# A change to a kernel

A Trainium2 kernel in raw Bass. Each change is traced through the code before it is run; then its result is given, and at the end why.

## The inputs

From the reference program:

~~~python
kernel_name = 'mk_flamingo_gated_d1_seqx_r8_c1d5ba'
~~~

The reference program's inputs, by name, type and shape:

~~~text
x: float32 [16, 128, 128]
ctx_768: float32 [16, 77, 96]
g_xattn: float32 [1]
g_ffn: float32 [1]
L0_xattn_Wq: float32 [128, 128]
L0_xattn_bq: float32 [128]
L0_xattn_Wkv: float32 [256, 96]
L0_xattn_bkv: float32 [256]
L0_xattn_Wo: float32 [128, 128]
L0_xattn_bo: float32 [128]
L0_ffn_Wg: float32 [4, 128, 4]
L0_ffn_bg: float32 [4, 4]
L0_ffn_W1: float32 [4, 128, 512]
L0_ffn_b1: float32 [4, 512]
L0_ffn_W2: float32 [4, 512, 128]
L0_ffn_b2: float32 [4, 128]
~~~

## The kernel

This version passes the check below. Parts that the changes do not touch are left out, as marked.

~~~python
from contextlib import ExitStack
import concourse.bass as bass
from concourse import mybir
P = 128
F32 = mybir.dt.float32
F32R = mybir.dt.float32r
BF16 = mybir.dt.bfloat16
ALU = mybir.AluOpType
ACT = mybir.ActivationFunctionType
AX = mybir.AxisListType
EPS = 1e-5
def flamingo_gated_block(
# ... lines 13 to 30 left out
):
    B, L, D = x.shape
    M, C = ctx_in.shape[1:]
    ROUNDS, _, E = Wg.shape
    F = W1.shape[2]
    H = 16
    DH = D // H
    SCALE = float(DH) ** -0.5
    HQ = 32 // DH
    NQ = P // 32
    N = B * L
    CH = 512
    NC = N // CH
    TC = CH // P
    NF = F // P
    STEPS = ROUNDS * NC
    HM = HQ * M
    PAIRS = STEPS // 2
    TP = 2 * TC
# ... lines 50 to 53 left out
    KC = 3
    RP = -(-HM // KC)
    rows_of = [min(RP, HM - RP * c) for c in range(KC)]
# ... lines 57 to 62 left out
    with ExitStack() as stack:
        def sb(name, shape, dt=F32):
            return stack.enter_context(nc.sbuf_tensor(name, shape, dt))
        def sem(name):
            return stack.enter_context(nc.semaphore(name))
        ps = stack.enter_context(nc.psum_tensor("ps", [P, 8, CH], F32))
        ident = sb("ident", [P, P])
        head_at = sb("head_at", [P, NQ, HQ])
        head_mask = sb("head_mask", [P, HQ])
        row_head = sb("row_head", [P, KC, HQ, DH])
        before = sb("before", [P, E, E])
        after = sb("after", [P, E, E])
        minus_half = sb("minus_half", [P, B])
        gates = sb("gates", [P, 2])
        tgates = sb("tgates", [P, 2])
        NCOL = E * NF + E + 3
        rows_in = sb("rows_in", [NCOL, P])
# ... lines 80 to 88 stand in the diff
        bg_row = sb("bg_row", [P, ROUNDS * E])
        wq_in = sb("wq_in", [P, D])
        wk_in = sb("wk_in", [P, C])
        wv_in = sb("wv_in", [P, C])
        wo_in = sb("wo_in", [P, D])
        wT = sb("wT", [P, 4, P])
# ... lines 95 to 99 left out
        w2_lo = sb("w2_lo", [P, E * NF * D], F32R)
        x_sb = sb("x_sb", [P, B, D])
        x1_sb = x_sb
        stats = sb("stats", [P, B, 6])
        mv = sb("mv", [P, B, 2])
        veps = sb("veps", [P, B])
# ... lines 106 to 113 stand in the diff
        cur = sb("cur", [P, N])
        x_lo = sb("x_lo", [P, NC, CH], F32R)
        x_hi = sb("x_hi", [P, NC, CH], F32R)
        lga = sb("lga", [P, TP, E])
# ... lines 118 to 127 left out
        cwT = sb("cwT", [TP * E, P])
        cwb_even = sb("cwb_even", [P, 2, E, CH])
        attention = ExitStack()
        def early(name, shape, dt=F32):
            return attention.enter_context(nc.sbuf_tensor(name, shape, dt))
        w1_in = early("w1_in", [P, E * F])
        w2_in = early("w2_in", [P, E * NF * D])
        ctx_sb = early("ctx_sb", [M, B, C])
        ctxT = early("ctxT", [C, B, 2, M])
        xnT = early("xnT", [P, 2, CH])
        kT = early("kT", [P, B * M])
        q_hi = early("q_hi", [P, 2, CH], F32R)
        q_lo = early("q_lo", [P, 2, CH], F32R)
# ... lines 141 to 147 stand in the diff
        contrib = sb("contrib", [P, 2, CH])
        g_sb = sb("g_sb", [P, NF, CH])
        h_hi = sb("h_hi", [P, 2, NF, CH], F32R)
        h_lo = sb("h_lo", [P, 2, NF, CH], F32R)
# ... lines 152 to 163 left out
        c_ready = sem("c_ready")
        headmask_ready = sem("headmask_ready")
        tg_ready = sem("tg_ready")
        fill_done = sem("fill_done")
# ... lines 168 to 174 left out
        bo_gated = sem("bo_gated")
        xadd_done = sem("xadd_done")
        job_mm = sem("job_mm")
        job_act = sem("job_act")
        job_dve = sem("job_dve")
        q_hi_done = sem("q_hi_done")
        k_stage = sem("k_stage")
# ... lines 182 to 192 stand in the diff
        wg_split = sem("wg_split")
        xt_done = sem("xt_done")
        cur_ready = sem("cur_ready")
        x_hi_done = sem("x_hi_done")
# ... lines 197 to 215 left out
        SC = 0
# ... lines 217 to 219 left out
        def acc(b):
            return ps[:, 6 + b % 2, :]
# ... lines 222 to 224 left out
        def job(key, reader, bank):
            jobs[key] = (len(jobs), reader, len(readers[reader]) + 1, bank, last_on.get(bank))
            readers[reader].append(key)
            last_on[bank] = key
        job("W", "act", 0)
        job("COLS", "act", 1)
        job(("CTX", 0), "act", 2)
        job(("K", 0), "act", 3)
# ... lines 233 to 253 stand in the diff
            job(key, reader, TB + turn[0] % 2)
            turn[0] += 1
        for b in range(B):
            first, second = between(b)
            next_job(("PT", b, 0), "act")
            for key, reader in first:
                next_job(key, reader)
            next_job(("PT", b, 1), "act")
# ... lines 262 to 267 stand in the diff
                eng.wait_ge(job_act, n)
            elif reader == "dve":
                eng.wait_ge(job_dve, n)
            elif reader == "router":
                eng.wait_ge(gate_step, 2)
            else:
                eng.wait_ge(cwT_moved, 1)
        def written(eng, key):
# ... lines 276 to 282 stand in the diff
            return bank(("CWT", 0))[0:TP * E, 0:P] if q == 0 else ps[0:TP * E, 7, 0:P]
        WP = E * F // 8
        W_AT = 4
        def router_at(u):
            q = u // (2 * E) + 1
            at = u % (2 * E)
# ... lines 289 to 299 left out
        def _(sp):
# ... lines 301 to 309 left out
            sp.dma_start(gates[:, 0:1], g_xattn.rearrange("(o a) -> o a", o=1).to_broadcast([P, 1])).then_inc(gates_ld, 16)
            sp.dma_start(gates[:, 1:2], g_ffn.rearrange("(o a) -> o a", o=1).to_broadcast([P, 1])).then_inc(gates_ld, 16)
            sp.dma_start(bo_in[:, :], bo.unsqueeze(0).to_broadcast([P, D])).then_inc(small_ld, 16)
            load_x(2)
            load_x(3)
            sp.dma_start(bg_row[:, :], bg.rearrange("r e -> (r e)").unsqueeze(0)
                          .to_broadcast([P, ROUNDS * E])).then_inc(moe_ld, 16)
# ... lines 317 to 321 left out
            def spread_weights(q):
# ... lines 323 to 326 left out
                sp.dma_start(cw_d[q % 2], cwT[:, :]).then_inc(cw_st, 16)
                sp.wait_ge(cw_st, 16 * (q + 1))
                for i in (2 * q, 2 * q + 1):
# ... lines 330 to 332 left out
                    sp.dma_start(cwb[c].rearrange("p e n -> p (e n)"),
                                 cw_d[q % 2].rearrange("(i r) p -> i (r p)", i=2)[i % 2].unsqueeze(0)
                                 .to_broadcast([P, E * CH])).then_inc(cwb_ld[c], 16)
# ... lines 336 to 343 left out
        def _(pool):
# ... lines 345 to 357 left out
            nc.gpsimd.affine_select(out=head_at[:, :, :], in_=head_at[:, :, :], compare_op=ALU.is_ge, fill=0.0,
                                    base=DH - 1, pattern=[[32, NQ], [DH, HQ]],
                                    channel_multiplier=-1).then_inc(c_ready, 1)
# ... lines 361 to 364 left out
            nc.gpsimd.affine_select(out=row_head[:, :, :, :], in_=row_head[:, :, :, :], compare_op=ALU.is_ge,
                                    fill=0.0, base=M - 1, pattern=[[-RP, KC], [M, HQ], [0, DH]],
                                    channel_multiplier=-1).then_inc(c_ready, 1)
            nc.gpsimd.affine_select(out=before[:, :, :], in_=before[:, :, :], compare_op=ALU.is_ge, fill=0.0,
                                    base=-1, pattern=[[1, E], [-1, E]], channel_multiplier=0).then_inc(c_ready, 1)
            nc.gpsimd.affine_select(out=after[:, :, :], in_=after[:, :, :], compare_op=ALU.is_ge, fill=0.0,
                                    base=-1, pattern=[[-1, E], [1, E]], channel_multiplier=0).then_inc(c_ready, 1)
            def rstd_of(norm, c):
                n, tt = LN.index((norm, c)) + 1, slice(TC * c, TC * (c + 1))
                pool.wait_ge(mv_ready, TC * n)
                nc.gpsimd.tensor_scalar(veps[:, tt], mv[:, tt, 1], EPS, None, ALU.add).then_inc(veps_ready, 1)
                pool.wait_ge(veps_ready, n)
                nc.gpsimd.tensor_tensor(rstd[:, tt], veps[:, tt], minus_half[:, tt], ALU.pow).then_inc(rstd_ready, 1)
            def normalise(norm, c):
                pool.wait_ge(rstd_ready, LN.index((norm, c)) + 1)
                if norm == 1:
                    written(pool, ("XN", c))
                for b in range(TC * c, TC * (c + 1)):
                    nc.gpsimd.tensor_scalar(xn[:, b, :], x_sb[:, b, :], mv[:, b, 0:1], rstd[:, b:b + 1],
                                            ALU.subtract, ALU.mult).then_inc(xn_ready, 1)
            headm = head_mask[:, :].unsqueeze(2).to_broadcast([P, HQ, M])
            def stage_k(b):
# ... lines 387 to 393 left out
                nc.gpsimd.tensor_tensor(k_f[:, :, :], kb, headm, ALU.mult).then_inc(k_stage, 1)
                nc.gpsimd.tensor_tensor(k_hi[:, s, :].rearrange("p (h m) -> p h m", m=M), kb, headm,
                                        ALU.mult).then_inc(k_stage, 1)
                pool.wait_ge(k_stage, 3 * b + 2)
                nc.gpsimd.tensor_tensor(k_lo[:, s, :], k_f[:, :, :].rearrange("p h m -> p (h m)"), k_hi[:, s, :].bitcast(F32),
                                        ALU.subtract).then_inc(k_stage, 1)
            def add_bias(b):
# ... lines 401 to 403 left out
                if b % TC == 0 and b > 0:
                    pool.wait_ge(xn_ready, TC * LN.index((0, b // TC)))
                nc.gpsimd.tensor_tensor(x_sb[:, b, :], x_sb[:, b, :], bo_row[:, :], ALU.add).then_inc(xadd_done, 1)
            def split_w(p):
                s = slice(p * WP, (p + 1) * WP)
                pool.wait_ge(w_hi, 2 * p + 2)
                nc.gpsimd.tensor_tensor(w1_lo[:, s], w1_in[:, s], w1_hi[:, s].bitcast(F32),
                                        ALU.subtract).then_inc(w_split, 1)
                nc.gpsimd.tensor_tensor(w2_lo[:, s], w2_in[:, s], w2_hi[:, s].bitcast(F32),
                                        ALU.subtract).then_inc(w_split, 1)
            rstd_of(0, 0)
            rstd_of(0, 1)
            pool.wait_ge(headmask_ready, 1)
            stage_k(0)
            stage_k(1)
            normalise(0, 1)
            pool.wait_ge(small_ld, 16)
# ... lines 421 to 435 stand in the diff
            rstd_of(1, NC - 1)
            normalise(1, NC - 1)
        @block.scalar
        def _(act):
            act.dma_start(rows_in[0:E * NF, :], b1.rearrange("e (k p) -> (e k) p", p=P)).then_inc(rows_ld, 16)
            act.dma_start(rows_in[E * NF:E * NF + E, :], b2).then_inc(rows_ld, 16)
            act.dma_start(rows_in[NCOL - 3:NCOL - 2, :], bq.unsqueeze(0)).then_inc(rows_ld, 16)
            for t in range(2):
                act.dma_start(rows_in[NCOL - 2 + t:NCOL - 1 + t, :].rearrange("o (h d) -> o h d", h=H),
                              bkv_v[t].unsqueeze(0)).then_inc(rows_ld, 16)
            for c in range(NC):
# ... lines 447 to 456 stand in the diff
                nc.scalar.activation(ctxT[:, TC * c:TC * (c + 1), :, :],
                                     bank(("CTX", c))[0:C, 0:TC * M].rearrange("p (b m) -> p b m", b=TC)
                                     .unsqueeze(2).to_broadcast([C, TC, 2, M]), ACT.Copy).then_inc(job_act, 1)
            def move_k(c):
                written(act, ("K", c))
                if c == 0:
                    moved(act, "COLS")
                nc.scalar.activation(kT[:, TC * M * c:TC * M * (c + 1)], bank(("K", c))[:, 0:TC * M],
                                     ACT.Identity, bias=bk_c[:, 0:1]).then_inc(job_act, 1)
            def move_xn(c):
                written(act, ("XN", c))
                if c >= 2:
                    written(act, ("Q", c - 2))
                nc.scalar.activation(xnT[:, c % 2, :], bank(("XN", c)), ACT.Copy).then_inc(job_act, 1)
            def stage_q(c):
                written(act, ("Q", c))
# ... lines 473 to 486 stand in the diff
                    act.wait_ge(pv_done, b)
# ... lines 488 to 493 stand in the diff
                    act.wait_ge(moe_ld, 16 * 4)
                nc.scalar.activation(w1_hi[:, w], w1_in[:, w], ACT.Copy).then_inc(w_hi, 1)
                nc.scalar.activation(w2_hi[:, w], w2_in[:, w], ACT.Copy).then_inc(w_hi, 1)
            def move_cur(c):
                if c < NC - 1:
                    written(act, ("XT", c))
                    nc.scalar.activation(cur[:, CH * c:CH * (c + 1)], bank(("XT", c)), ACT.Copy).then_inc(job_act, 1)
                else:
                    act.wait_ge(xt_done, 1)
                    nc.scalar.activation(cur[:, CH * c:CH * (c + 1)], ps[:, 7, :], ACT.Copy).then_inc(cur_ready, 1)
# ... lines 504 to 506 left out
            def move_cwT(q):
# ... lines 508 to 512 left out
                nc.scalar.activation(cwT[:, :], CWT(q), ACT.Copy).then_inc(cwT_moved, 1)
            move_ctx(0)
            move_k(0)
            move_xn(0)
            stage_q(0)
            act.wait_ge(gates_ld, 32)
# ... lines 519 to 546 stand in the diff
                if u >= 1:
                    act.wait_ge(lo_done, NF * (u - 1) + k + 1)
                e = u % E
                nc.scalar.activation(g_sb[:, k, :], ps[:, k, :], ACT.Gelu_apprx_tanh,
                                     bias=b1_c[:, e * NF + k:e * NF + k + 1]).then_inc(gelu_done, 1)
            def high(u, k):
                act.wait_ge(gelu_done, NF * u + k + 1)
                if u >= 2:
                    act.wait_ge(y_done, u - 1)
                nc.scalar.activation(h_hi[:, u % 2, k, :], g_sb[:, k, :], ACT.Copy).then_inc(hi_done, 1)
            def hidden(u):
                gelu(u, 0)
                gelu(u, 1)
                high(u, 0)
                gelu(u, 2)
                high(u, 1)
# ... lines 563 to 573 stand in the diff
                    gate(q)
                if at_move:
                    move_cwT(q)
        @block.vector
        def _(dve):
            nc.vector.memset(v_st[:, :, :, :, :, :], 0.0).then_inc(fill_done, 1)
            def moments(norm, c):
# ... lines 581 to 585 left out
                    nc.vector.bn_stats(stats[:, b, :], x_sb[:, b, :]).then_inc(bn_step, 1)
                dve.wait_ge(bn_step, TC * (LN.index((norm, c)) + 1))
                for b in range(TC * c, TC * (c + 1)):
# ... lines 589 to 595 stand in the diff
                written(dve, ("V", c, k))
                if c >= 2:
                    dve.wait_ge(pv_done, TC * (c - 1))
                n = rows_of[k]
                nc.vector.tensor_tensor(
                    v_st[0:n, c % 2, k, :, :, DH * k:DH * k + PW].rearrange("p b q w -> p (b q) w"),
# ... lines 602 to 626 stand in the diff
                nc.vector.scalar_tensor_tensor(out=x1_sb[:, b, :], in0=acc(b)[:, 2 * L:2 * L + D],
                                               scalar=tgates[:, 0:1], in1=x_sb[:, b, :],
                                               op0=ALU.mult, op1=ALU.add).then_inc(x1_done, 1)
            def split_x(i):
                c = i % NC
                if i < NC - 1:
                    moved(dve, ("XT", c))
                elif i == NC - 1:
                    dve.wait_ge(cur_ready, 1)
                else:
                    dve.wait_ge(added, E * (i - NC) + E)
                    dve.wait_ge(w1_done, E * NF * (i - NC + 1))
                cc = cur[:, c * CH:(c + 1) * CH]
                nc.vector.tensor_copy(x_hi[:, c, :], cc).then_inc(x_hi_done, 1)
                dve.wait_ge(x_hi_done, i + 1)
                nc.vector.tensor_tensor(x_lo[:, c, :], cc, x_hi[:, c, :].bitcast(F32),
                                        ALU.subtract).then_inc(x_split, 1)
            def low(u, k):
                dve.wait_ge(hi_done, NF * u + k + 1)
                if u >= 2:
                    dve.wait_ge(y_done, u - 1)
                nc.vector.tensor_tensor(h_lo[:, u % 2, k, :], g_sb[:, k, :],
                                        h_hi[:, u % 2, k, :].bitcast(F32), ALU.subtract).then_inc(lo_done, 1)
            def share(u):
# ... lines 651 to 655 left out
                nc.vector.scalar_tensor_tensor(out=contrib[:, u % 2, :], in0=ps[:, YB + u % 2, :],
                                               scalar=b2_c[:, e:e + 1], in1=cwb[i % NC][:, e, :],
                                               op0=ALU.add, op1=ALU.mult).then_inc(y_read, 1)
            def add_share(u):
# ... lines 660 to 664 left out
                nc.vector.tensor_tensor(cc, cc, contrib[:, u % 2, :], ALU.add).then_inc(added, 1)
            def router(q):
# ... lines 667 to 706 left out
            def weights(q):
                dve.wait_ge(th_done, q + 1)
                nc.vector.tensor_scalar(wgt[:, :, :], th[:, :, :], 0.5, 0.5, ALU.mult,
                                        ALU.add).then_inc(wgt_done, 1)
# ... lines 711 to 720 left out
            def finish(c):
                dve.wait_ge(fin_mm, c + 1)
                nc.vector.scalar_tensor_tensor(
                    out=out_sb[:, TC * c:TC * (c + 1), :], in0=ps[:, FIN[c], :].rearrange("p (b d) -> p b d", b=TC),
                    scalar=tgates[:, 1:2], in1=x1_sb[:, TC * c:TC * (c + 1), :],
                    op0=ALU.mult, op1=ALU.add).then_inc(fin_done, 1)
            moments(0, 0)
            dve.wait_ge(c_ready, 3)
            nc.vector.tensor_reduce(head_mask[:, :], head_at[:, :, :].rearrange("p q h -> p h q"), AX.X,
                                    ALU.add).then_inc(headmask_ready, 1)
            dve.wait_ge(rstd_ready, 1)
            for b in range(TC):
                nc.vector.tensor_scalar(xn[:, b, :], x_sb[:, b, :], mv[:, b, 0:1], rstd[:, b:b + 1],
                                        ALU.subtract, ALU.mult).then_inc(xn_first, 1)
# ... lines 735 to 790 stand in the diff
                if u + 1 < UNITS:
                    low(u + 1, 0)
                if u >= 1:
# ... lines 794 to 797 left out
                if u + 1 < UNITS:
                    low(u + 1, 1)
                if u % E == 0 and E <= u < UNITS - (NC - 1) * E:
                    split_x(i - 1 + NC)
# ... lines 802 to 808 stand in the diff
                if at_weights:
                    weights(q)
                share(u)
# ... lines 812 to 816 left out
        def _(pe):
            mm = nc.tensor.matmul
            tr = nc.tensor.transpose
# ... lines 820 to 823 left out
            pe.wait_ge(c_ready, 1)
# ... lines 825 to 828 left out
            tr(bank("W")[:, 3 * P:4 * P], wo_in[:, :], ident[:, :]).then_inc(job_mm, 1)
            pe.wait_ge(rows_ld, 16 * 5)
            tr(bank("COLS")[:, 0:NCOL], rows_in[:, :], ident[0:NCOL, 0:NCOL]).then_inc(job_mm, 1)
# ... lines 832 to 838 left out
            def project_k(c):
                key = ("K", c)
                claim(key)
                moved(pe, ("CTX", c))
                mm(bank(key)[:, 0:TC * M].rearrange("p (b m) -> p b m", b=TC), wT[0:C, 1, :],
                   ctxT[:, TC * c:TC * (c + 1), 0, :], start=True, stop=True).then_inc(job_mm, 1)
            def transpose_xn(c):
                key = ("XN", c)
                claim(key)
                if c == 0:
                    pe.wait_ge(xn_first, TC)
                else:
                    pe.wait_ge(xn_ready, TC * LN.index((0, c)))
                for t in range(TC):
                    m = tr(bank(key)[:, t * L:(t + 1) * L], xn[:, TC * c + t, :], ident[:, :])
                m.then_inc(job_mm, 1)
            def project_q(c):
                key = ("Q", c)
                claim(key)
                moved(pe, ("XN", c))
                mm(bank(key), wT[:, 0, :], xnT[:, c % 2, :], start=True, stop=True).then_inc(job_mm, 1)
            def project_v(c, k):
                key = ("V", c, k)
                claim(key)
                n = rows_of[k]
                for t in range(TC):
                    m = mm(bank(key)[0:n, t * NQ * PW:(t + 1) * NQ * PW].rearrange("p (q w) -> p q w", q=NQ),
                           ctxT[:, TC * c + t, :, :].rearrange("p i m -> p (i m)")[:, lead[k]:lead[k] + n],
                           wT[0:C, 2, :].rearrange("p (q w) -> p q w", q=NQ)[:, :, DH * k:DH * k + PW],
                           start=True, stop=True)
                m.then_inc(job_mm, 1)
            passes = ((q_hi, k_hi), (q_hi, k_lo), (q_lo, k_hi))
            def scores(b, half):
                c, at = b // TC, slice(b % TC * L, b % TC * L + L)
                if half == 0:
# ... lines 874 to 880 stand in the diff
                        t = mm(ps[:, SC + q, 0:HM], qs[rows, c % 2, at], ks[rows, b % 2, :],
                               start=n == 0, stop=n == len(passes) - 1)
                t.then_inc(scores_done, 1)
            def transpose_probs(b, g):
                key = ("PT", b, g)
                claim(key)
                pe.wait_ge(exp_done, 2 * b + (1 if g == 0 else 2))
                for k in range(PG):
                    q, c = (PG * g + k) // KC, (PG * g + k) % KC
                    n, at = rows_of[c], q * HM + RP * c
                    t = tr(bank(key)[0:n, k * L:(k + 1) * L], prob[:, b % 2, at:at + n], ident[:, :])
                t.then_inc(job_mm, 1)
            def weigh_values(b):
                c = b // TC
                moved(pe, ("PT", b, 2))
                moved(pe, ("V", c, 2))
                if b == 0:
                    moved(pe, "BO")
                if b >= 2:
                    pe.wait_ge(x1_done, b - 1)
# ... lines 901 to 914 stand in the diff
            def transpose_x(c):
                if c < NC - 1:
                    claim(("XT", c))
                    into = bank(("XT", c))
                else:
                    into = ps[:, 7, :]
                pe.wait_ge(xn_ready, TC * LN.index((1, c)))
                for t in range(TC):
                    m = tr(into[:, t * L:(t + 1) * L], xn[:, TC * c + t, :], ident[:, :])
                m.then_inc(job_mm if c < NC - 1 else xt_done, 1)
            def logits(q):
# ... lines 926 to 933 left out
                for t in range(TP):
                    o = LG(q)[:, t * 2 * E:(t + 1) * 2 * E]
                    c, at = 2 * q % NC + t // TC, slice(t % TC * P, t % TC * P + P)
# ... lines 937 to 939 left out
            def transpose_weights(q):
                if q == 0:
                    claim(("CWT", 0))
                pe.wait_ge(cw_ready, q + 1)
                if q >= 1:
                    pe.wait_ge(cwT_moved, q)
                tr(CWT(q), cw[:, :, :, :].rearrange("p i e t -> p (i e t)"),
                   ident[:, :]).then_inc(job_mm if q == 0 else cwT_done, 1)
            def up(u):
# ... lines 949 to 951 left out
                for k in range(NF):
# ... lines 953 to 957 left out
                    mm(ps[:, k, :], w1_lo[:, w], x_hi[:, c, :], start=False, stop=True).then_inc(w1_done, 1)
# ... lines 959 to 981 left out
            project_k(0)
            transpose_xn(0)
            project_q(0)
            pe.wait_ge(bv_wide, 1)
            mm(bank("BO")[:, 0:D], bv_w[:, :], wT[:, 3, :], start=True, stop=True).then_inc(job_mm, 1)
# ... lines 987 to 992 stand in the diff
                    scores(b + 1, 0)
# ... lines 994 to 1036 stand in the diff
                if u + 1 < UNITS:
# ... lines 1038 to 1046 stand in the diff
                    logits(q)
                if at_transpose:
                    transpose_weights(q)
                if u % E == 1 and i > STEPS - NC:
# ... lines 1051 to 1055 left out
def kernel(**inputs):
# ... lines 1057 to 1062 left out
    for name in _INS:
        a = _np.ascontiguousarray(inputs[name])
        arrays[f"in_{name}_dram"] = a
        args.append(nc.dram_tensor(f"in_{name}_dram", a.shape, _mybir.dt.from_np(a.dtype), kind="ExternalInput").ap())
    x = inputs["x"]
    args.append(nc.dram_tensor("out_0_dram", x.shape, _mybir.dt.float32, kind="ExternalOutput").ap())
# ... lines 1069 to 1071 left out
~~~

## The check

Each version is built for the chip and then run in the instruction-level simulator with its race detector on. The run must end, and the outputs must be finite and agree with the reference within bounds. A version can fail by a data race, a semaphore race, a deadlock, NaN or inf, wrong values, a read of memory that it has not written, or a refusal by the build. The simulator fills memory that was never written with NaN and refuses most reads of bytes that still belong to an earlier tile.

## Change 1, to the kernel above

~~~diff
--- before.py
+++ after.py
@@ -80,9 +80,9 @@
         cols = sb("cols", [P, NCOL])
         b1_c = cols[:, 0:E * NF]
         b2_c = cols[:, E * NF:E * NF + E]
-        bq_c = cols[:, NCOL - 3:NCOL - 2]
         bk_c = cols[:, NCOL - 2:NCOL - 1]
         bv_c = cols[:, NCOL - 1:NCOL]
+        bq_s = sb("bq_s", [P, 1])
         bv_w = sb("bv_w", [P, D])
         bo_in = sb("bo_in", [P, D])
         bo_row = sb("bo_row", [P, D])
@@ -106,8 +106,11 @@
         rstd = sb("rstd", [P, B])
         xn = sb("xn", [P, B, D])
         out_sb = xn
-        mx = sb("mx", [P, H])
-        rT_sb = sb("rT_sb", [P, L])
+        least = sb("least", [P, 2, H])
+        den = sb("den", [P, H])
+        rden = sb("rden", [P, H])
+        rden_w = sb("rden_w", [P, 2, D])
+        rT_sb = sb("rT_sb", [P, 2, L])
         oT_sb = sb("oT_sb", [P, 2, L])
         v_st = sb("v_st", [P, 2, KC, TC, NQ, 32])
         probT = sb("probT", [P, NQ * KC, L])
@@ -141,7 +144,6 @@
         k_f = early("k_f", [P, HQ, M])
         k_hi = early("k_hi", [P, 2, HM], F32R)
         k_lo = early("k_lo", [P, 2, HM], F32R)
-        shifted = early("shifted", [P, NQ, HM])
         prob = early("prob", [P, 2, NQ * HM])
         attention.close()
         cwb_odd = sb("cwb_odd", [P, 2, E, CH])
@@ -182,11 +184,14 @@
         w_hi = sem("w_hi")
         w_split = sem("w_split")
         scores_done = sem("scores_done")
-        mx_done = sem("mx_done")
-        sub_done = sem("sub_done")
+        least_done = sem("least_done")
         exp_done = sem("exp_done")
         pv_done = sem("pv_done")
-        rec_done = sem("rec_done")
+        den_done = sem("den_done")
+        rden_done = sem("rden_done")
+        rw_done = sem("rw_done")
+        rT_done = sem("rT_done")
+        rT_moved = sem("rT_moved")
         oT_ready = sem("oT_ready")
         wo_done = sem("wo_done")
         x1_done = sem("x1_done")
@@ -233,21 +238,20 @@
         job(("XN", 0), "act", 4)
         job(("Q", 0), "dve", 5)
         job("BO", "dve", 6)
+        job(("V", 0, 0), "dve", 7)
+        job(("V", 0, 1), "dve", 4)
+        job(("V", 0, 2), "dve", 5)
+        XT_AT = (8, 12)
         def between(b):
             c, r = b // TC + 1, b % TC
             first, second = [], []
-            if b == 0:
-                first.append((("V", 0, 0), "dve"))
-                second += [(("V", 0, 1), "dve"), (("V", 0, 2), "dve")]
             if c < NC:
-                first += [[(("CTX", c), "act")], [(("K", c), "act")], [(("Q", c), "dve")], [(("V", c, 1), "dve")]][r]
-                second += [[], [(("XN", c), "act")], [(("V", c, 0), "dve")], [(("V", c, 2), "dve")]][r]
-            if r == TC - 1 and c >= 2:
-                second.append((("XT", c - 2), "act"))
-            if b == B - 3:
+                first += [[(("CTX", c), "act")], [(("XN", c), "act")], [(("V", c, 0), "dve")], [(("V", c, 2), "dve")]][r]
+                second += [[(("K", c), "act")], [(("Q", c), "dve")], [(("V", c, 1), "dve")], []][r]
+            if b in XT_AT:
+                second.append((("XT", XT_AT.index(b)), "act"))
+            if b == B - 2:
                 second.append((("LG", 0), "router"))
-            if b == B - 1:
-                second.append((("CWT", 0), "cwT"))
             return first, second
         turn = [0]
         def next_job(key, reader):
@@ -262,6 +266,8 @@
             next_job(("PT", b, 2), "act")
             for key, reader in second:
                 next_job(key, reader)
+        next_job(("CWT", 0), "cwT")
+        next_job(("XT", 2), "act")
         def moved(eng, key):
             reader, n = jobs[key][1:3]
             if reader == "act":
@@ -276,7 +282,8 @@
             eng.wait_ge(job_mm, jobs[key][0] + 1)
         def bank(key):
             return ps[:, jobs[key][3], :]
-        LN = [(0, 0), (0, 1), (0, 2), (1, 0), (0, 3), (1, 1), (1, 2), (1, 3)]
+        LN = [(0, 0), (0, 1), (0, 2), (0, 3), (1, 0), (1, 1), (1, 2), (1, 3)]
+        POOL_LN = {4: (0, 2), 6: (0, 3), 7: (1, 0), 11: (1, 1), 15: (1, 2)}
         def LG(q):
             return bank(("LG", 0))[:, 0:TP * 2 * E] if q == 0 else ps[:, 6, 0:TP * 2 * E]
         def CWT(q):
@@ -421,15 +428,11 @@
             pool.wait_ge(tg_ready, 1)
             nc.gpsimd.tensor_scalar(bo_in[:, :], bo_in[:, :], tgates[:, 0:1], None, ALU.mult).then_inc(bo_gated, 1)
             for b in range(B):
-                c, r = b // TC, b % TC
-                if r == 0 and 2 <= c + 1 < NC:
-                    rstd_of(0, c + 1)
-                    normalise(0, c + 1)
-                if r == 2 and 1 <= c:
-                    rstd_of(1, c - 1)
-                    normalise(1, c - 1)
                 if b + 2 < B:
                     stage_k(b + 2)
+                if b in POOL_LN:
+                    rstd_of(*POOL_LN[b])
+                    normalise(*POOL_LN[b])
                 add_bias(b)
                 if W_AT <= b < W_AT + 8:
                     split_w(b - W_AT)
@@ -447,10 +450,11 @@
                 act.dma_start(ctx_sb[:, TC * c:TC * c + TC, :],
                               ctx_in.rearrange("b m c -> m b c")[:, TC * c:TC * c + TC, :]).then_inc(ctx_ld[c], 16)
             written(act, "W")
-            nc.scalar.activation(wT[:, 0, :], bank("W")[:, 0:P], ACT.Copy)
+            nc.scalar.activation(wT[:, 0, :], bank("W")[:, 0:P], ACT.Copy, scale=-SCALE)
             nc.scalar.activation(wT[0:C, 1:3, :], bank("W")[0:C, P:3 * P].rearrange("p (a b) -> p a b", a=2), ACT.Copy)
             nc.scalar.activation(wT[:, 3, :], bank("W")[:, 3 * P:4 * P], ACT.Copy).then_inc(job_act, 1)
             written(act, "COLS")
+            nc.scalar.activation(bq_s[:, :], bank("COLS")[:, NCOL - 3:NCOL - 2], ACT.Copy, scale=-SCALE)
             nc.scalar.activation(cols[:, :], bank("COLS")[:, 0:NCOL], ACT.Copy).then_inc(job_act, 1)
             def move_ctx(c):
                 written(act, ("CTX", c))
@@ -473,14 +477,17 @@
                 if c >= 2:
                     act.wait_ge(scores_done, 2 * TC * (c - 1))
                 nc.scalar.activation(q_hi[:, c % 2, :], bank(("Q", c)), ACT.Identity,
-                                     bias=bq_c[:, 0:1]).then_inc(q_hi_done, 1)
+                                     bias=bq_s[:, 0:1]).then_inc(q_hi_done, 1)
             def exponentials(b, half):
-                at = slice(half * 2 * HM, (half + 1) * 2 * HM)
-                act.wait_ge(sub_done, 2 * b + half + 1)
+                act.wait_ge(least_done, 2 * b + half + 1)
                 if b >= 2 and half == 0:
                     written(act, ("PT", b - 2, 2))
-                nc.scalar.activation(prob[:, b % 2, at], shifted[:, :, :].rearrange("p q n -> p (q n)")[:, at],
-                                     ACT.Exp, scale=SCALE).then_inc(exp_done, 1)
+                    act.wait_ge(den_done, b - 1)
+                for h in range(2 * HQ * half, 2 * HQ * (half + 1)):
+                    q, j = h // HQ, h % HQ
+                    t = nc.scalar.activation(prob[:, b % 2, h * M:(h + 1) * M], ps[:, SC + q, j * M:(j + 1) * M],
+                                             ACT.Exp, scale=-1.0, bias=least[:, b % 2, h:h + 1])
+                t.then_inc(exp_done, 1)
             def move_pt(b, g):
                 written(act, ("PT", b, g))
                 if b >= 1:
@@ -488,6 +495,17 @@
                 nc.scalar.activation(probT[0:RP, PG * g:PG * (g + 1), :],
                                      bank(("PT", b, g))[0:RP, :].rearrange("p (c l) -> p c l", l=L),
                                      ACT.Copy).then_inc(job_act, 1)
+            def widen_rden(b):
+                act.wait_ge(rden_done, b + 1)
+                if b >= 2:
+                    act.wait_ge(rT_done, b - 1)
+                nc.scalar.activation(rden_w[:, b % 2, :].rearrange("p (h d) -> p h d", h=H),
+                                     rden[:, :].unsqueeze(2).to_broadcast([P, H, DH]), ACT.Copy).then_inc(rw_done, 1)
+            def move_rT(b):
+                act.wait_ge(rT_done, b + 1)
+                if b >= 2:
+                    act.wait_ge(oT_ready, b - 1)
+                nc.scalar.activation(rT_sb[:, b % 2, :], acc(b)[:, L:2 * L], ACT.Copy).then_inc(rT_moved, 1)
             def split_w(p):
                 w = slice(p * WP, (p + 1) * WP)
                 if p == 0:
@@ -519,28 +537,38 @@
             nc.scalar.activation(tgates[:, :], gates[:, :], ACT.Tanh).then_inc(tg_ready, 1)
             act.wait_ge(c_ready, 1)
             nc.scalar.activation(bv_w[:, :], ident[:, :], ACT.Identity, scale=0.0, bias=bv_c[:, 0:1]).then_inc(bv_wide, 1)
+            exponentials(0, 0)
+            exponentials(0, 1)
             for b in range(B):
                 c, r = b // TC + 1, b % TC
-                exponentials(b, 0)
                 move_pt(b, 0)
+                if b >= 1:
+                    widen_rden(b - 1)
+                if b + 1 < B:
+                    exponentials(b + 1, 0)
                 if c < NC:
                     if r == 0:
                         move_ctx(c)
                     if r == 1:
-                        move_k(c)
-                    if r == 2:
-                        stage_q(c)
-                exponentials(b, 1)
+                        move_xn(c)
                 move_pt(b, 1)
                 move_pt(b, 2)
-                if c < NC and r == 1:
-                    move_xn(c)
-                if r == TC - 1 and c >= 2:
-                    move_cur(c - 2)
+                if b >= 1:
+                    move_rT(b - 1)
+                if b + 1 < B:
+                    exponentials(b + 1, 1)
+                if c < NC:
+                    if r == 0:
+                        move_k(c)
+                    if r == 1:
+                        stage_q(c)
+                if b in XT_AT:
+                    move_cur(XT_AT.index(b))
                 if W_AT <= b < W_AT + 8:
                     split_w(b - W_AT)
-                if b == B - 2:
+                if b == 15:
                     gate(0)
+            widen_rden(B - 1)
             move_cwT(0)
             def gelu(u, k):
                 act.wait_ge(w1_done, NF * u + k + 1)
@@ -563,11 +591,20 @@
                 gelu(u, 3)
                 high(u, 2)
                 high(u, 3)
-            hidden(0)
+            gelu(0, 0)
+            move_rT(B - 1)
+            gelu(0, 1)
+            high(0, 0)
+            gelu(0, 2)
+            high(0, 1)
+            gelu(0, 3)
+            high(0, 2)
+            high(0, 3)
+            move_cur(2)
             for u in range(UNITS):
                 if u + 1 < UNITS:
                     hidden(u + 1)
-                if u == 2:
+                if u == 3:
                     move_cur(NC - 1)
                 q, _, _, at_gate, _, at_move = router_at(u)
                 if at_gate:
@@ -589,7 +626,7 @@
                     nc.vector.bn_aggr(mv[:, b, :], stats[:, b, :]).then_inc(mv_ready, 1)
             def low_q(c):
                 dve.wait_ge(q_hi_done, c + 1)
-                nc.vector.scalar_tensor_tensor(out=q_lo[:, c % 2, :], in0=bank(("Q", c)), scalar=bq_c[:, 0:1],
+                nc.vector.scalar_tensor_tensor(out=q_lo[:, c % 2, :], in0=bank(("Q", c)), scalar=bq_s[:, 0:1],
                                                in1=q_hi[:, c % 2, :].bitcast(F32),
                                                op0=ALU.add, op1=ALU.subtract).then_inc(job_dve, 1)
             def stage_v(c, k):
@@ -602,25 +639,27 @@
                     bank(("V", c, k))[0:n, 0:TC * NQ * PW].rearrange("p (b w) -> p b w", w=PW),
                     row_head[0:n, k, k:k + 2, :].rearrange("p h d -> p (h d)").unsqueeze(1)
                     .to_broadcast([n, TC * NQ, PW]), ALU.mult).then_inc(job_dve, 1)
-            mx_v = mx[:, :].rearrange("p (q h) -> p q h", q=NQ)
-            def shift(b, half):
+            def smallest(b, half):
                 two = slice(2 * half, 2 * half + 2)
                 scores = ps[:, SC + 2 * half:SC + 2 * half + 2, 0:HM].rearrange("p q (h m) -> p q h m", m=M)
                 dve.wait_ge(scores_done, 2 * b + half + 1)
-                nc.vector.tensor_reduce(mx_v[:, two, :], scores, AX.X, ALU.max).then_inc(mx_done, 1)
-                dve.wait_ge(mx_done, 2 * b + half + 1)
+                if b >= 2:
+                    dve.wait_ge(exp_done, 2 * b - 2)
+                nc.vector.tensor_reduce(least[:, b % 2, :].rearrange("p (q h) -> p q h", q=NQ)[:, two, :], scores, AX.X,
+                                        ALU.min).then_inc(least_done, 1)
+            def denominators(b):
+                dve.wait_ge(exp_done, 2 * b + 2)
+                nc.vector.tensor_reduce(den[:, :], prob[:, b % 2, :].rearrange("p (h m) -> p h m", m=M), AX.X,
+                                        ALU.add).then_inc(den_done, 1)
+                dve.wait_ge(den_done, b + 1)
                 if b >= 1:
-                    dve.wait_ge(exp_done, 2 * b + half - 1)
-                nc.vector.tensor_tensor(shifted[:, two, :].rearrange("p q (h m) -> p q h m", m=M), scores,
-                                        mx_v[:, two, :].unsqueeze(3).to_broadcast([P, 2, HQ, M]),
-                                        ALU.subtract).then_inc(sub_done, 1)
+                    dve.wait_ge(rw_done, b)
+                nc.vector.reciprocal(rden[:, :], den[:, :]).then_inc(rden_done, 1)
             def normalise_o(b):
-                dve.wait_ge(pv_done, b + 1)
-                nc.vector.reciprocal(rT_sb[:, :], acc(b)[:, L:2 * L]).then_inc(rec_done, 1)
-                dve.wait_ge(rec_done, b + 1)
+                dve.wait_ge(rT_moved, b + 1)
                 if b >= 2:
                     dve.wait_ge(wo_done, b - 1)
-                nc.vector.tensor_tensor(oT_sb[:, b % 2, :], acc(b)[:, 0:L], rT_sb[:, :], ALU.mult).then_inc(oT_ready, 1)
+                nc.vector.tensor_tensor(oT_sb[:, b % 2, :], acc(b)[:, 0:L], rT_sb[:, b % 2, :], ALU.mult).then_inc(oT_ready, 1)
             def add_residual(b):
                 dve.wait_ge(wo_done, b + 1)
                 dve.wait_ge(xadd_done, b + 1)
@@ -735,56 +774,59 @@
             moments(0, 1)
             moved(dve, "COLS")
             low_q(0)
+            smallest(0, 0)
+            smallest(0, 1)
+            written(dve, "BO")
+            dve.wait_ge(bo_gated, 1)
+            nc.vector.scalar_tensor_tensor(out=bo_row[:, :], in0=bank("BO")[:, 0:D], scalar=tgates[:, 0:1],
+                                           in1=bo_in[:, :], op0=ALU.mult, op1=ALU.add).then_inc(job_dve, 1)
+            dve.wait_ge(fill_done, 1)
+            dve.wait_ge(c_ready, 5)
+            for k in range(KC):
+                stage_v(0, k)
             for b in range(B):
                 c, r = b // TC + 1, b % TC
-                shift(b, 0)
+                if b + 1 < B:
+                    smallest(b + 1, 0)
+                denominators(b)
+                if b + 1 < B:
+                    smallest(b + 1, 1)
                 if b >= 2:
                     add_residual(b - 2)
-                if b == 0:
-                    written(dve, "BO")
-                    dve.wait_ge(bo_gated, 1)
-                    nc.vector.scalar_tensor_tensor(out=bo_row[:, :], in0=bank("BO")[:, 0:D], scalar=tgates[:, 0:1],
-                                                   in1=bo_in[:, :], op0=ALU.mult, op1=ALU.add).then_inc(job_dve, 1)
-                    dve.wait_ge(fill_done, 1)
-                    dve.wait_ge(c_ready, 5)
-                    stage_v(0, 0)
-                if c < NC and r == 2:
-                    low_q(c)
-                if c < NC and r == 3:
-                    stage_v(c, 1)
-                shift(b, 1)
                 if b >= 1:
                     normalise_o(b - 1)
-                if b == 0:
-                    stage_v(0, 1)
-                    stage_v(0, 2)
-                if c < NC and r == 2:
-                    stage_v(c, 0)
-                if c < NC and r == 3:
-                    stage_v(c, 2)
-                if r == 3 and 1 <= c < NC - 1:
+                if c < NC:
+                    if r == 2:
+                        low_q(c)
+                        stage_v(c, 0)
+                    if r == 3:
+                        stage_v(c, 1)
+                        stage_v(c, 2)
+                if r == 2 and 1 <= c < NC - 1:
                     moments(0, c + 1)
-                if r == 1 and c >= 2:
+                if r == 2 and c >= 2:
                     moments(1, c - 2)
-                if r == 0 and c >= 3:
-                    split_x(c - 3)
+                if b == 9:
+                    split_x(0)
+                if b == 13:
+                    split_x(1)
+                if b == 14:
+                    router(0)
+                if b == 15:
+                    weights(0)
                 if b == W_AT:
                     dve.wait_ge(moe_ld, 16 * 4)
                     nc.vector.tensor_copy(wg_s[:, :, 0, :], wg_in[:, :, :]).then_inc(wg_split, 1)
                     dve.wait_ge(wg_split, 1)
                     nc.vector.tensor_tensor(wg_s[:, :, 1, :], wg_in[:, :, :], wg_s[:, :, 0, :].bitcast(F32),
                                             ALU.subtract).then_inc(wg_split, 1)
-                if b == B - 3:
-                    router(0)
-                if b == B - 2:
-                    weights(0)
             add_residual(B - 2)
             low(0, 0)
             normalise_o(B - 1)
             low(0, 1)
             low(0, 2)
+            low(0, 3)
             split_x(NC - 2)
-            low(0, 3)
             for u in range(UNITS):
                 i = u // E
                 q, _, at_router, _, at_weights, _ = router_at(u)
@@ -802,7 +844,7 @@
                 if u + 1 < UNITS:
                     low(u + 1, 2)
                     low(u + 1, 3)
-                if u == 2:
+                if u == 3:
                     split_x(NC - 1)
                 if at_router:
                     router(q)
@@ -874,7 +916,7 @@
                     moved(pe, ("Q", c))
                     pe.wait_ge(k_stage, 3 * b + 3)
                 if b >= 1:
-                    pe.wait_ge(sub_done, 2 * b - 1 + half)
+                    pe.wait_ge(exp_done, 2 * b - 1 + half)
                 for n, (qs, ks) in enumerate(passes):
                     for q in (2 * half, 2 * half + 1):
                         rows = slice(32 * q, 32 * q + 32)
@@ -901,14 +943,12 @@
                 for k in range(KC):
                     n = rows_of[k]
                     for q in range(NQ):
-                        mm(acc(b)[32 * q:32 * q + 32, 0:L], v_st[0:n, c % 2, k, b % TC, q, :],
+                        t = mm(acc(b)[32 * q:32 * q + 32, 0:L], v_st[0:n, c % 2, k, b % TC, q, :],
                            probT[0:n, KC * q + k, :], start=k == 0, stop=k == KC - 1)
-                for k in range(KC):
-                    n = rows_of[k]
-                    for q in range(NQ):
-                        t = mm(acc(b)[32 * q:32 * q + 32, L:2 * L], row_head[0:n, k, :, :].rearrange("p h d -> p (h d)"),
-                               probT[0:n, KC * q + k, :], start=k == 0, stop=k == KC - 1)
                 t.then_inc(pv_done, 1)
+            def transpose_rden(b):
+                pe.wait_ge(rw_done, b + 1)
+                tr(acc(b)[:, L:2 * L], rden_w[:, b % 2, :], ident[:, :]).then_inc(rT_done, 1)
             def project_o(b):
                 pe.wait_ge(oT_ready, b + 1)
                 mm(acc(b)[:, 2 * L:2 * L + D], oT_sb[:, b % 2, :], wT[:, 3, :], start=True, stop=True).then_inc(wo_done, 1)
@@ -987,6 +1027,8 @@
             moved(pe, "COLS")
             scores(0, 0)
             scores(0, 1)
+            for k in range(KC):
+                project_v(0, k)
             for b in range(B):
                 c, r = b // TC + 1, b % TC
                 if b + 1 < B:
@@ -994,43 +1036,42 @@
                 if b >= 1:
                     weigh_values(b - 1)
                 transpose_probs(b, 0)
-                if b == 0:
-                    project_v(0, 0)
                 if c < NC:
                     if r == 0:
                         transpose_ctx(c)
-                    if r == 1:
-                        project_k(c)
-                    if r == 2:
-                        project_q(c)
-                    if r == 3:
-                        project_v(c, 1)
-                if b + 1 < B:
-                    scores(b + 1, 1)
-                transpose_probs(b, 1)
-                transpose_probs(b, 2)
-                if b >= 1:
-                    project_o(b - 1)
-                if b == 0:
-                    project_v(0, 1)
-                    project_v(0, 2)
-                if c < NC:
                     if r == 1:
                         transpose_xn(c)
                     if r == 2:
                         project_v(c, 0)
                     if r == 3:
                         project_v(c, 2)
-                if r == TC - 1 and c >= 2:
-                    transpose_x(c - 2)
-                if b == B - 3:
+                if b + 1 < B:
+                    scores(b + 1, 1)
+                if b >= 1:
+                    transpose_rden(b - 1)
+                transpose_probs(b, 1)
+                transpose_probs(b, 2)
+                if b >= 2:
+                    project_o(b - 2)
+                if c < NC:
+                    if r == 0:
+                        project_k(c)
+                    if r == 1:
+                        project_q(c)
+                    if r == 2:
+                        project_v(c, 1)
+                if b in XT_AT:
+                    transpose_x(XT_AT.index(b))
+                if b == B - 2:
                     logits(0)
-                if b == B - 1:
-                    transpose_weights(0)
+            weigh_values(B - 1)
+            transpose_rden(B - 1)
+            project_o(B - 2)
+            transpose_weights(0)
+            transpose_x(2)
             pe.wait_ge(w_split, 16)
-            pe.wait_ge(sub_done, 2 * B)
+            pe.wait_ge(exp_done, 2 * B)
             up(0)
-            weigh_values(B - 1)
             for u in range(UNITS):
                 i = u // E
                 q, at_logits, _, _, _, at_transpose = router_at(u)
@@ -1038,9 +1079,9 @@
                     up(u + 1)
                 if u == 0:
                     project_o(B - 1)
-                    moved(pe, ("XT", NC - 2))
+                    moved(pe, ("XT", 2))
                     pe.wait_ge(cwT_moved, 1)
-                if u == 2:
+                if u == 3:
                     pe.wait_ge(x1_done, B)
                     transpose_x(NC - 1)
                 if at_logits:
~~~

### Trace

1. Hunks in order.
- Columns: `bq_c` goes and buffer `bq_s` [P,1] comes.
- Buffers: `mx` and `shifted` go. `least`, `den`, `rden` and `rden_w` come, and `rT_sb` gets two slots.
- Semaphores: `mx_done`, `sub_done` and `rec_done` go. `least_done`, `den_done`, `rden_done`, `rw_done`, `rT_done` and `rT_moved` come.
- Job table: V(0,*) gets fixed banks 7, 4, 5; `between` is rearranged; CWT and XT 2 move after the loop.
- `LN` is reordered and `POOL_LN` drives Pool.
- ACT: weights and bias scaled by `-SCALE`, per-head exponentials straight from PSUM, `widen_rden`, `move_rT`, a new loop order.
- DVE: `smallest`, `denominators`, a shorter `normalise_o`, a new loop order.
- PE: `scores` waits on `exp_done`, the ones-matmul for denominators is replaced by `transpose_rden`, a new loop order.

2. Sizes. `sb("x_sb", [P, B, D])`, TC = CH/P = 4 and `POOL_LN` reaching b = 15 give B = 16, NC = 4, with L = 128. `shifted` leaves and the additions are a few KiB, so no space sum is needed.

3. Arithmetic. Does the sign work? Q and its bias carry -SCALE, so PSUM holds -s. `least` is min(-s) = -max(s). `ACT.Exp, scale=-1.0, bias=least` gives exp(s - max s). `low_q` uses the same `bq_s`. Values are sound.

4. `bq_s` is written on ACT before the `cols` activation that increments `job_act`. Its readers are `stage_q` on ACT, after `moved(act, "COLS")` in `move_k(0)`, and `low_q`, after `moved(dve, "COLS")`. The increment sits on the following ACT instruction in a FIFO engine, and nothing earlier reads the bytes.

5. PE issue order against the job table, since `written` waits on `jobs[key][0] + 1`. Table per b: PT0, first, PT1, PT2, second. PE: PT0; r0 CTX, r1 XN, r2 V0, r3 V2; PT1, PT2; r0 K, r1 Q, r2 V1; then XT, LG. After the loop come CWT and XT 2. The orders agree. ACT reads PT0, CTX or XN, PT1, PT2, K, XT: agrees. DVE reads Q0, BO, V00, V01, V02, then Q1, V10, V11, V12: agrees. Numbering is consistent; whether the waits can be met is a separate question.

6. Banks of the rotating jobs, `TB + turn[0] % 2`. Turns: b=0 gives PT00 0, CTX1 1, PT01 2, PT02 3, K1 4. b=1 gives PT10 5, XN1 6, PT11 7, PT12 8, Q1 9. b=2 gives PT20 10, V(1,0) 11, PT21 12, PT22 13, V(1,1) 14. b=3 gives PT30 15, V(1,2) 16. So V(1,0) follows Q1 directly on the same bank, and V(1,2) follows V(1,1) directly on the same bank. `last_on.get(bank)` records exactly these predecessors. The body of `claim` is left out; `moved` and the recorded predecessor show what a claim has to wait for.

7. Trip b=0. DVE has done `smallest(0,*)`, BO and V00 to V02 before the loop, so `job_dve` is 5. PE: `scores(1,0)` needs `exp_done` 1; PT00 and CTX1 claim rotating banks that V(0,*) left, already staged; then `scores(1,1)`. DVE: `smallest(1,0)`, `denominators(0)` with `exp_done` 2, `smallest(1,1)` with `scores_done` 4. All are met. ACT then runs exponentials(1,1) and `move_k(1)`.

8. Trip b=1. PE: `scores(2,0)` waits `exp_done` 3; `weigh_values(0)`; PT10; XN1 claims K1's bank, moved by ACT in trip 0; `scores(2,1)`; `transpose_rden(0)` needs `widen_rden(0)`, which ACT issues after `move_pt(1, 0)` and which needs `rden_done` 1 from DVE trip 0. PT11, PT12 and Q1 follow. DVE: `smallest(2,1)` gets `scores_done` 6, then `normalise_o(0)` gets `rT_moved` 1 from ACT after `move_pt(1, 2)`. At r = 1 DVE takes no job, so Q1 stays unread by DVE and `job_dve` remains 5. ACT runs `stage_q(1)`.

9. Trip b=2 on PE: `scores(3,0)` waits `exp_done` 2·3-1 = 5, from exponentials(2,0) in ACT trip 1: met. `weigh_values(1)` and PT20 proceed. Next is r == 2, `project_v(1, 0)`. Its `claim(key)` must wait for Q1 to be moved: reader "dve", sixth in that list (Q0, BO, V00, V01, V02, Q1), so `job_dve` >= 6. Only after it does PE issue `scores(b + 1, 1)`, that is `scores(3,1)`.

10. Trip b=2 on DVE: `smallest(3, 0)` waits `scores_done` 7, given by `scores(3,0)`. `denominators(2)` waits `exp_done` 6, from ACT trip 1. Then `smallest(3, 1)` runs `dve.wait_ge(scores_done, 2 * b + half + 1)` with b = 3, half = 1: `scores_done` >= 8. Only after it, below `add_residual(0)` and `normalise_o(1)`, comes `low_q(c)` under `if r == 2:`, the sixth `job_dve`.

11. Can anything break this? The eighth `scores_done` is given only by `scores(3,1)`, behind `project_v(1,0)` in PE's stream. The sixth `job_dve` is given only by `low_q(1)`, behind `smallest(3,1)` in DVE's stream. Each sequencer takes its instructions in order, and the Trainium skill calls VectorE a strict FIFO; PE's reorder only pulls weight loads ahead and keeps matmuls in program order. PE waits for 6 with the count at 5; DVE waits for 8 with the count at 7. The cycle is closed on every schedule.

12. The old order is worth a comparison. Removed lines had `low_q(c)` before `shift(b, 1)`, and V(c,0) after `scores(b + 1, 1)` on PE, so the V claim came after the scores. The new code moved V(c,0) ahead of those scores and `low_q` behind the reduction that needs them.

13. The same pattern repeats at b=3: V(1,2) claims V(1,1)'s bank before `scores(4,1)`, while `stage_v(1,1)` sits after `smallest(4,1)`. It would block too, but trip 2 comes first.

14. Remaining places, briefly. `den` is overwritten in trip b behind the wait for `exp_done` 2b+2, which ACT gives only after `least_done` 2b+2 from `smallest(b,1)`, and DVE issues that after its reciprocal of b-1. `least` slot reuse waits `exp_done` 2b-2, covering exponentials(b-2,1). `rden_w` and `rT_sb` reuse wait on `rT_done` and `oT_ready`. `transpose_rden` clears written-bits in the acc bank only after the PV groups there are complete. None of these is met before trip 2's stop.

15. Weighing: the certain fault is the PE and DVE cycle in trip b=2, and no race or wrong value is found earlier. The one unseen piece is the body of `claim`; if it waits for the recorded predecessor, as `jobs[key][4]` is built for, the run is expected to stop with PE on `job_dve` and DVE on `scores_done`, and the other engines behind them.

Verdict before the run: it deadlocks (chance of passing: 4 in 100).

### Result

The version deadlocked.

~~~text
DeadlockException: Deadlock detected!
simulate(): machine quiescent with 35 timeline(s) still parked — deadlock:
  core 0 I-216: parked on SemWait { wait: SyncWait { sync_type: semaphore, id: 136, ant_name: Some("scores_done"), wait_mode: sem_ge_imm, wait_value: Some(8), wait_reg: None }, receive_overhead_ns: 8 }
  core 0 I-2663: parked on SemWait { wait: SyncWait { sync_type: semaphore, id: 136, ant_name: Some("scores_done"), wait_mode: sem_ge_imm, wait_value: Some(8), wait_reg: None }, receive_overhead_ns: 11 }
  core 0 I-4674: parked on SemWait { wait: SyncWait { sync_type: semaphore, id: 131, ant_name: Some("job_dve"), wait_mode: sem_ge_imm, wait_value: Some(6), wait_reg: None }, receive_overhead_ns: 29 }
  core 0 I-520: parked on SemWait { wait: SyncWait { sync_type: semaphore, id: 129, ant_name: Some("job_mm"), wait_mode: sem_ge_imm, wait_value: Some(23), wait_reg: None }, receive_overhead_ns: 4 }
[cut]
~~~

## Trying a fix

Steps 9 to 11 found it: job_dve 6 is `project_v(1, 0)`'s claim, and scores_done 8 is `smallest(3, 1)`'s wait. Step 13 names the twin. `stage_v(c, 0)` and `stage_v(c, 2)` must also precede `add_residual` and `normalise_o`, since PT(b, 2) reuses their banks.

~~~diff
--- before.py
+++ after.py
@@ -790,10 +790,4 @@
                     smallest(b + 1, 0)
                 denominators(b)
-                if b + 1 < B:
-                    smallest(b + 1, 1)
-                if b >= 2:
-                    add_residual(b - 2)
-                if b >= 1:
-                    normalise_o(b - 1)
                 if c < NC:
                     if r == 2:
@@ -803,4 +797,10 @@
                         stage_v(c, 1)
                         stage_v(c, 2)
+                if b + 1 < B:
+                    smallest(b + 1, 1)
+                if b >= 2:
+                    add_residual(b - 2)
+                if b >= 1:
+                    normalise_o(b - 1)
                 if r == 2 and 1 <= c < NC - 1:
                     moments(0, c + 1)
~~~

Each moved job then needs only PE work issued before `scores(b + 1, 1)`. V(1,0) is also staged before `add_residual(0)`, whose `project_o(0)` follows PT(2,2), and before `normalise_o(1)`, which needs ACT's move of PT(2,2). No count, job order or buffer size changes. The later trips and the tail close on the printed lines; the left-out router and MoE lines, next to the shift from u == 2 to u == 3, are the remaining risk. Chance of passing: 82 in 100.

The patched version passed the check.

The run confirms that the version ends with correct results in the simulator; it was not run on a chip. The patch cures the fault. It gives up having `smallest(b + 1, 1)` ahead of the V staging, though staging V(c,0) and V(c,2) after it, before `add_residual`, would likely do. PE's order with the job table is another place. The bank clause was never run alone. "needs only PE work" is false: `low_q` also waits for ACT's `q_hi_done`. "Close on the printed lines" claims too much: the bank reasoning for the later trips also rests on the left-out body of `claim`.

## Why change 1 failed

The rule comes from the code: a wait is met only by an increment that its own waiters do not hold back. A job that releases a rotating bank must therefore come, on its reader, before any wait for work that PE issues behind the claim.

Before the change, `shift(b, 1)` waited for `scores(b, 1)`, which PE issues a trip earlier, and `add_residual(b - 2)` waited for a `project_o` of the trip before.

A chip would hang too (not run): these are real semaphore waits in in-order streams, and the Trainium skill, Debugging Trainium Hangs, lists unsatisfiable waits as a cause.

The trace in hindsight. Steps 9 to 11 decided it, and they hold. Step 14 is false where it says "None of these is met before trip 2's stop": `denominators(1)` overwrites `den` and `smallest(2, 0)` reuses a `least` slot, both in trip 1, and `transpose_rden(0)` runs there too. The reason given for the `least` reuse holds.

Steps 6, 9 and 15 rested on the unprinted body of `claim`, and step 7 on the unprinted start bank `TB`; the message's `job_dve` 6 beside `scores_done` 8 bears out that `claim` waits for the bank's recorded predecessor. Step 13's repeat in trip 3 was never reached.

The trace did not follow the banks on to PT(b,2), whose claim waits for V staging that stood below `add_residual` and `normalise_o`. The patched version puts that staging ahead of both.

To carry over. When a change reorders per-trip work on two engines that share rotating banks, list each bank's predecessor and check that the reader releasing it is issued before that reader's engine waits on anything queued behind the claim, directly or through a third engine.
